# A change to a kernel

A Trainium2 kernel in raw Bass. Each change is traced through the code before it is run; then its result is given, and at the end why.

## The inputs

From the reference program:

~~~python
kernel_name = 'mk_conv_preact_d2_conv_nchw64_r2_cadf5b'
~~~

The reference program's inputs, by name, type and shape:

~~~text
x: float32 [8, 32, 128, 128]
L0_conv_depthwise_weights: float32 [32, 1, 3, 3]
L0_conv_pointwise_weights: float32 [32, 32, 1, 1]
L0_conv_attention_weights: float32 [32, 32]
L0_conv_global_attention_weight: float32 [32, 32]
L1_conv_w_off: float32 [64, 32, 3, 3]
L1_conv_w_conv: float32 [32, 32, 3, 3]
L1_conv_b_conv: float32 [32]
~~~

## The kernel

This version passes the check below. Parts that the changes do not touch are left out, as marked.

~~~python
import concourse.bass as bass
from concourse import mybir
from contextlib import ExitStack
def deformable_preact_kernel(nc, x, dw_w, pw_w, att_w, glob_w, off_w, conv_w, conv_b, out):
    fp32 = mybir.dt.float32
    int32 = mybir.dt.int32
    bf16 = mybir.dt.bfloat16
    ALU = mybir.AluOpType
    ACT = mybir.ActivationFunctionType
    AX = mybir.AxisListType.X
    NB, C, H, W = x.shape
    Q = C
    P = 4 * Q
    BL = H // 4
    WP = W + 2
    HQ, WQ = H // 2, W // 2
    WQP = WQ + 2
    KR = 8
    NK = HQ // KR
    NG = BL // 4
    CH = KR * WQ
    TAPS = 9
    EPS = 1e-5
    DMA = 16
    LOADS, COPIES, QUADS = 4, 2, 16
    A_MOVES, B_MOVES = 16, 2
    STORES = [5, 4]
    NEXT_CONV1 = [[], [0, 1], [2, 3], [4, 5], [6, 7], [], [], []]
    LAST_CONV2 = [[], [], [], [], [0], [1, 2], [3, 4], [5, 6, 7]]
    END_CONV2 = [[], [], [], [], [0, 1], [2, 3], [4, 5], [6, 7]]
    CONV2_GROUPS = [0, 1, 4, 5, 2, 3, 6, 7]
    STORE_AFTER = [6, 8]
    X1_NORM = 5
    CONV2_SETUP = 3
    NEXT_BIAS = 6
    def jobs_behind(i, k):
        jobs = []
        if i + 1 < NB:
            jobs += [("b1", i + 1, 0)] if k == 0 else []
            jobs += [("x1", i + 1, m) for m in NEXT_CONV1[k]]
            jobs += [("bo", i + 1, 0)] if k == NEXT_BIAS else []
        if i >= 1:
            jobs += [("b2", i - 1, 0)] if k == CONV2_SETUP else []
            jobs += [("c2", i - 1, m) for m in (LAST_CONV2 if i + 1 < NB else END_CONV2)[k]]
        return jobs
    job_order = [("b1", 0, 0)] + [("x1", 0, m) for m in range(8)] + [("bo", 0, 0)]
    for image in range(NB):
        for chunk in range(NK):
            job_order += jobs_behind(image, chunk)
    job_order += [("b2", NB - 1, 0)] + [("c2", NB - 1, m) for m in range(8)]
    place = {job: n for n, job in enumerate(job_order)}
    ctx = ExitStack()
    with ctx:
        def sb(name, shape, dt=fp32):
            return ctx.enter_context(nc.sbuf_tensor(name, shape, dt))
        def pb(name, shape):
            return ctx.enter_context(nc.psum_tensor(name, shape, fp32))
        def sem(name):
            return ctx.enter_context(nc.semaphore(name))
        xa = sb("xa", [P, BL, WP])
        xb = sb("xb", [P, BL + 1, WP])
        mapa = sb("mapa", [P, BL, WP])
        mapb = sb("mapb", [P, BL + 1, WP])
        x1a = [sb(f"x1a{n}", [P, BL + 1, WP]) for n in range(3)]
        x1b = sb("x1b", [P, BL, WP])
        x1_quads = sb("x1_quads", [P, HQ + 2, WQP])
        row_diff = [sb(f"row_diff{n}", [P, KR + 1, WQP]) for n in range(2)]
        off_abs = [sb(f"off_abs{n}", [P, 2 * CH]) for n in range(2)]
        other_row = [sb(f"other_row{n}", [P, 3, KR, WQ]) for n in range(2)]
        other_col = [sb(f"other_col{n}", [P, KR, WQ]) for n in range(2)]
        beyond = sb("beyond", [P, 2 * CH], bf16)
        mapped = sb("mapped", [P, HQ, WQ])
        w1_base = sb("w1_base", [P, 3, 2 * C])
        w1 = sb("w1", [P, 3, 2 * C])
        wo_base = sb("wo_base", [P, 3, P])
        wo = [sb(f"wo{n}", [P, 3, P]) for n in range(2)]
        w2_base = sb("w2_base", [P, 3, 2 * C])
        w2 = sb("w2", [P, 3, 2 * C])
        mean_x = sb("mean_x", [P, 1])
        rstd_x = sb("rstd_x", [P, 1])
        mean_1 = [sb(f"mean_1{n}", [P, 1]) for n in range(3)]
        rstd_1 = [sb(f"rstd_1{n}", [P, 1]) for n in range(3)]
        stats_x = sb("stats_x", [P, NG, 6])
        stats_1 = sb("stats_1", [P, NG, 6])
        stats_c = sb("stats_c", [Q, 4, NG, 6])
        mv = sb("mv", [Q, 2])
        var_eps = sb("var_eps", [Q, 1])
        rs = sb("rs", [Q, 1])
        newton = sb("newton", [Q, 1])
        minus_one = sb("minus_one", [P, 1])
        bias_1 = sb("bias_1", [P, 1])
        bias_o = [sb(f"bias_o{n}", [P, 1]) for n in range(2)]
        bias_2 = sb("bias_2", [P, 1])
        conv_b_col = sb("conv_b_col", [P, 1])
        far = [sb(f"far{n}", [P, NK]) for n in range(2)]
        far_image = sb("far_image", [P, NB])
        centre_tap = sb("centre_tap", [P, 2 * C])
        ones = sb("ones", [P, 1])
        is_far = sb("is_far", [1, 1], int32)
# ... lines 100 to 131 left out
        cleared = sem("pads_cleared")
        xa_loaded = [sem(f"xa_loaded{n}") for n in range(2)]
        xb_copied = [sem(f"xb_copied{n}") for n in range(2)]
        x1b_copied = [sem(f"x1b_copied{n}") for n in range(2)]
# ... lines 136 to 152 left out
        b2_ready = sem("b2_ready")
        conv1_done = sem("conv1_done")
        x1_ready = sem("x1_ready")
        off_done = sem("off_done")
# ... lines 157 to 178 left out
        GENERAL_STEPS = 200
        NS = H // 32
        def by_pairs(rows, r0, c0):
            a = rows[:, r0:r0 + 1, c0:c0 + WQ]
            step = list(rows[:, 0:2, 0:1].ap[1])[0]
            return bass.AP(tensor=a.tensor, offset=a.offset,
                           ap=[list(a.ap[0]), [step, 2], [2 * step, KR // 2], [1, WQ]])
        def every_other_3(rows, r0):
            a = rows[:, r0:r0 + 1, 0:WQ]
            step = list(rows[:, 0:2, 0:1].ap[1])[0]
            return bass.AP(tensor=a.tensor, offset=a.offset,
                           ap=[list(a.ap[0]), [1, 3], [2 * step, KR // 2], [1, WQ]])
        HB = BL // 2
        def load_xa(queue, i, half):
            rows = x[i].rearrange("c (b r) w -> c b r w", r=4)
            b = slice(half * HB, half * HB + HB)
            for q in range(4):
                queue.dma_start(xa[Q * q:Q * q + Q, b, 1:W + 1], rows[:, b, q, :]).then_inc(xa_loaded[half], DMA)
        def split(tile):
            return tile.rearrange("p (n j) w -> p n j w", n=2)
        block = ctx.enter_context(nc.Block())
        @block.sync
        def _(sp):
# ... lines 202 to 206 left out
            def wait_apart(sem_, value):
                if not (isinstance(value, int) and value <= 0):
                    sp.wait_ge(sem_, value)
                    sp.sem_inc(sp_step, 1)
            def copy_xb(half):
                b, e = half * HB, half * HB + HB
                sp.dma_start(xb[0:2 * Q, b + 1:e + 1, :], xa[2 * Q:P, b:e, :]).then_inc(xb_copied[half], DMA)
                sp.dma_start(xb[2 * Q:P, b:e, :], xa[0:2 * Q, b:e, :]).then_inc(xb_copied[half], DMA)
            def copy_x1b(par, half):
                b, e = half * HB, half * HB + HB
                sp.dma_start(x1b[0:2 * Q, b:e, :], x1a[par][2 * Q:P, b:e, :]).then_inc(x1b_copied[half], DMA)
                sp.dma_start(x1b[2 * Q:P, b:e, :], x1a[par][0:2 * Q, b + 1:e + 1, :]).then_inc(x1b_copied[half], DMA)
            def move_quads(par, half):
                for wh in range(2):
                    for hh in range(2):
                        p = Q * (2 * wh + hh)
                        c0, c1, d0 = (0, WQ + 1, 1) if wh == 0 else (WQ - 1, W, 0)
                        for q in range(4):
                            mid = 9 if q < 2 else 8
                            lo, hi = (0, mid) if half == 0 else (mid, 17 if q < 2 else 16)
                            if hh == 0 and q == 0:
                                lo = max(lo, 1)
                            if hh == 1 and q == 1:
                                hi = min(hi, 16)
                            sp.dma_start(x1_quads[p:p + Q, 4 * lo + q:4 * (hi - 1) + q + 1:4, d0:d0 + c1 - c0],
                                         x1a[par][Q * q:Q * q + Q, HQ // 4 * hh + lo:HQ // 4 * hh + hi,
                                                  1 + c0:1 + c1]).then_inc(quad_x1[half], DMA)
            def move_mapa(half):
                for q in range(4):
                    for wh in range(2):
                        for hh in range(2):
                            p = Q * (2 * wh + hh)
                            b = HQ // 4 * hh + HQ // 8 * half
                            r = HQ // 2 * half + q
                            sp.dma_start(mapa[Q * q:Q * q + Q, b:b + HQ // 8, 1 + WQ * wh:1 + WQ * wh + WQ],
                                         mapped[p:p + Q, r:r + HQ // 2 - 3:4, :]).then_inc(mapa_moved[half], DMA)
            def copy_mapb(half):
                n = HQ // 8 * WP
                lower = mapa[2 * Q:P, :, :].rearrange("p (h b) w -> p h (b w)", h=2)
                upper = mapa[0:2 * Q, :, :].rearrange("p (h b) w -> p h (b w)", h=2)
                to_lower = mapb[0:2 * Q, 1:BL + 1, :].rearrange("p (h b) w -> p h (b w)", h=2)
                to_upper = mapb[2 * Q:P, 0:BL, :].rearrange("p (h b) w -> p h (b w)", h=2)
                sp.dma_start(to_lower[:, :, n * half:n * half + n], lower[:, :, n * half:n * half + n])\
                  .then_inc(mapb_copied[half], DMA)
                sp.dma_start(to_upper[:, :, n * half:n * half + n], upper[:, :, n * half:n * half + n])\
                  .then_inc(mapb_copied[half], DMA)
            def store(i, par, part):
                image = out[i].rearrange("c (b r) w -> c b r w", r=4)
                b, e = part * HB, part * HB + HB
                for q in range(1, 4):
                    sp.dma_start(image[:, b:e, q - 1, :], x1a[par][Q * q:Q * q + Q, b:e, 1:W + 1])\
                      .then_inc(stored[part], DMA)
                b0, e0 = (1, HB) if part == 0 else (HB, BL)
                sp.dma_start(image[:, b0 - 1:e0 - 1, 3, :], x1a[par][0:Q, b0:e0, 1:W + 1]).then_inc(stored[part], DMA)
                if part == 0:
                    sp.dma_start(image[:, BL - 1:BL, 3, :], x1a[par][0:Q, BL:BL + 1, 1:W + 1])\
                      .then_inc(stored[part], DMA)
            sp.dma_start(w_off_sb, off_w.rearrange("o c a b -> o (c a b)")).then_inc(l1_load, DMA)
            sp.dma_start(w_conv_sb, conv_w.rearrange("o c a b -> o (c a b)")).then_inc(l1_load, DMA)
            for half in range(2):
                load_xa(sp, 0, half)
            for j in range(4):
                sp.dma_start(conv_b_col[Q * j:Q * j + Q, :],
                             conv_b.rearrange("(c o) -> c o", o=1)).then_inc(b_load, DMA)
            sp.wait_ge(cleared, 1)
            for half in range(2):
                sp.wait_ge(xa_loaded[half], LOADS * DMA)
                copy_xb(half)
            sp.wait_ge(conv1_done, 5)
            load_xa(sp, 1, 0)
            sp.wait_ge(x1_ready, 5)
            copy_x1b(0, 0)
            sp.wait_ge(conv1_done, 8)
            load_xa(sp, 1, 1)
            sp.wait_ge(x1_ready, 8)
            copy_x1b(0, 1)
            move_quads(0, 0)
            move_quads(0, 1)
            for half in range(2):
                sp.wait_ge(xa_loaded[half], 2 * LOADS * DMA)
                copy_xb(half)
            for i in range(NB):
                prev, nxt, after = i >= 1, i + 1 < NB, i + 2 < NB
                if prev:
                    sp.wait_ge(off_done, NK * i)
                    copy_x1b(i % 3, 1)
                if i >= 2:
                    sp.wait_ge(out_ready, 8 * (i - 1))
                    store(i - 2, (i - 2) % 3, 1)
                if prev:
                    sp.wait_ge(mapped_ready, NK * i)
                    move_quads(i % 3, 1)
                    if i >= 2:
                        sp.wait_ge(conv2_done, 8 * (i - 1))
                    move_mapa(1)
                    sp.wait_ge(map_pads, i)
                    for half in range(2):
                        sp.wait_ge(mapa_moved[half], A_MOVES * DMA * i)
                        copy_mapb(half)
                if nxt:
                    sp.wait_ge(x1_ready, 8 * (i + 1) + 8)
                    sp.wait_ge(mapped_ready, NK * i + 5)
                    move_quads((i + 1) % 3, 0)
                    copy_x1b((i + 1) % 3, 0)
                if after:
                    for half in range(2):
                        sp.wait_ge(xa_loaded[half], LOADS * DMA * (i + 3))
                        copy_xb(half)
                sp.wait_ge(mapped_ready, NK * i + 4)
                if prev:
                    sp.wait_ge(conv2_done, 8 * (i - 1) + 4)
                else:
                    sp.wait_ge(s_setup["dve"], 6)
                move_mapa(0)
                if prev:
                    sp.wait_ge(out_ready, 8 * (i - 1) + STORE_AFTER[0])
                    store(i - 1, (i - 1) % 3, 0)
            sp.wait_ge(mapped_ready, NK * NB)
            sp.wait_ge(conv2_done, 8 * (NB - 1))
            move_mapa(1)
            sp.wait_ge(map_pads, NB)
            for half in range(2):
                sp.wait_ge(mapa_moved[half], A_MOVES * DMA * NB)
                copy_mapb(half)
            sp.wait_ge(out_ready, 8 * (NB - 1))
            store(NB - 2, (NB - 2) % 3, 1)
            for part in range(2):
                sp.wait_ge(out_ready, 8 * (NB - 1) + STORE_AFTER[part])
                store(NB - 1, (NB - 1) % 3, part)
            for part in range(2):
                sp.wait_ge(stored[part], STORES[part] * DMA * NB)
            sp.wait_ge(is_far_ready, 1)
            with sp.If(sp.value_load(is_far[0:1, 0:1], min_val=0, max_val=1) != 0):
                with sp.Fori(0, NB) as b:
                    v = b + NB
                    wait_apart(conv1_done, 8 * v)
                    wait_apart(off_done, NK * v)
                    for half in range(2):
                        load_xa(sp, b, half)
                    for half in range(2):
                        wait_apart(xa_loaded[half], LOADS * DMA * (v + 1))
                        copy_xb(half)
                    wait_apart(x1_ready, 8 * v + 8)
                    for half in range(2):
                        copy_x1b(0, half)
                    wait_apart(conv2_done, 8 * v)
                    wait_apart(map_pads, v + 1)
                    for k in range(NK):
                        for band in range(NS):
                            wait_apart(source_used, NK * NS * b + NS * k + band + 1)
                            for q in range(4):
                                for r in range(4):
                                    first = 8 * band + (r + 1) // 4
                                    sp.dma_start(source[Q * q:Q * q + Q, r:32:4, :],
                                                 x1a[0][Q * ((r + 1) % 4):Q * ((r + 1) % 4) + Q,
                                                        first:first + 8, 1:W + 1]).then_inc(source_loaded, DMA)
                        if k % 4 == 3:
                            wait_apart(mapped_ready, NK * v + k + 1)
                            move_mapa(k // 4)
                            wait_apart(mapa_moved[k // 4], A_MOVES * DMA * (v + 1))
                            copy_mapb(k // 4)
                    wait_apart(out_ready, 8 * v + 8)
# ... lines 369 to 373 left out
        def _(pe):
# ... lines 375 to 382 left out
            def transpose_l1_weights():
                pe.wait_ge(s_setup["dve"], 5)
                for t in range(TAPS):
                    nc.tensor.matmul(off_ps[0][:, 64 * t:64 * t + 64],
                                     off_rep[:, t, :, :].rearrange("p r c -> p (r c)"), ident, start=True, stop=True)
                for t in range(TAPS):
                    last = nc.tensor.matmul(off_ps[1][:, 32 * t:32 * t + 32],
                                            conv_rep[:, t, :, :].rearrange("p r c -> p (r c)"), ident[0:32, 0:32],
                                            start=True, stop=True)
                last.then_inc(s_setup["pe"], 1)
            def conv_group(bank, weights, rows_b, rows_a, g):
                b0 = 4 * g if g else 1
                n0 = 0 if g else W
                last = None
                for kx in range(3):
                    nc.tensor.matmul(bank[0:64, n0:4 * W], weights[:, kx, :], rows_b[:, b0:4 * g + 4, kx:kx + W],
                                     start=(kx == 0), stop=(kx == 2))
                    last = nc.tensor.matmul(bank[64:128, :], weights[:, kx, :], rows_a[:, 4 * g:4 * g + 4, kx:kx + W],
                                            start=(kx == 0), stop=(kx == 2))
                if g == 0:
                    for kx in range(3):
                        nc.tensor.matmul(bank[32:64, 0:W], weights[:, kx, C:2 * C], rows_b[:, 0, kx:kx + W],
                                         start=(kx == 0), stop=(kx == 2))
                        last = nc.tensor.matmul(bank[0:32, 0:W], weights[:, kx, 0:C], rows_b[:, BL, kx:kx + W],
                                                start=(kx == 0), stop=(kx == 2))
                return last
            def mean_sum(bank, col, weights, mean):
                last = None
                for t in range(2):
                    for kx in range(3):
                        last = nc.tensor.matmul(bank[64 * t:64 * t + 64, col:col + 1], weights[:, kx, :], mean[:, :],
                                                start=(kx == 0), stop=(kx == 2))
                return last
            def bank(job):
                n = place[job]
                if n >= 3:
                    kind, i, m = job_order[n - 3]
                    if kind == "x1":
                        pe.wait_ge(x1_ready, 8 * i + m + 1)
                    elif kind == "c2":
                        pe.wait_ge(out_ready, 8 * i + m + 1)
                    elif kind == "b1":
                        pe.wait_ge(b1_ready, i + 1)
                    elif kind == "bo":
                        pe.wait_ge(bo_ready, i + 1)
                    else:
                        pe.wait_ge(b2_ready, i + 1)
                return c_ps[n % 3]
            def conv1_bias(i, ps):
                pe.wait_ge(w1_ready, i + 1)
                mean_sum(ps, 0, w1, mean_x).then_inc(b1_summed, 1)
            def conv1(i, m, ps):
                if m == 0:
                    pe.wait_ge(x_pads, i + 1)
                conv_group(ps, w1, xb, xa, m).then_inc(conv1_done, 1)
            def offsets_bias(i, wpar, par, ps):
                pe.wait_ge(wo_ready, i + 1)
                for kx in range(3):
                    last = nc.tensor.matmul(ps[:, 0:1], wo[wpar][:, kx, :], mean_1[par][:, :],
                                            start=(kx == 0), stop=(kx == 2))
                last.then_inc(bo_summed, 1)
            def conv2_bias(i, par, ps):
                pe.wait_ge(w2_ready, i + 1)
                mean_sum(ps, 0, w2, mean_1[par]).then_inc(b2_summed, 1)
            def conv2(i, m, ps):
                if m == 0:
                    for half in range(2):
                        pe.wait_ge(mapa_moved[half], A_MOVES * DMA * (i + 1))
                        pe.wait_ge(mapb_copied[half], B_MOVES * DMA * (i + 1))
                conv_group(ps, w2, mapb, mapa, CONV2_GROUPS[m]).then_inc(conv2_done, 1)
            def job_of(job):
                kind, i, m = job
                ps = bank(job)
                if kind == "b1":
                    conv1_bias(i, ps)
                elif kind == "x1":
                    conv1(i, m, ps)
                elif kind == "bo":
                    offsets_bias(i, i % 2, i % 3, ps)
                elif kind == "b2":
                    conv2_bias(i, i % 3, ps)
                else:
                    conv2(i, m, ps)
            def offsets(wpar, par, k):
                for n, rows in enumerate((x1a[par], x1b)):
                    for kx in range(3):
                        last = nc.tensor.matmul(off_ps[k % 2][:, CH * n:CH * n + CH], wo[wpar][:, kx, :],
                                                rows[:, 4 * k:4 * k + 4, kx:kx + W], start=(kx == 0), stop=(kx == 2))
                last.then_inc(off_done, 1)
# ... lines 472 to 489 left out
            with pe.If(pe.value_load(is_far[0:1, 0:1], min_val=0, max_val=1) != 0):
                with pe.Fori(0, NB) as b:
                    v = b + NB
                    conv1_bias(v, c_ps[2])
                    for m in range(NG):
                        if m >= 2:
# ... lines 496 to 510 left out
        def _(act):
# ... lines 512 to 515 left out
            def fill(rows, mean):
                shape = [rows.shape[0]] + list(rows.shape[1:])
                value = mean
                for _ in shape[2:]:
                    value = value.unsqueeze(2)
                return act.activation(rows, value.broadcast_to(shape), ACT.Copy)
            def pad_x(i):
                act.wait_ge(x_mean, i + 1)
                for half in range(2):
                    act.wait_ge(xb_copied[half], COPIES * DMA * (i + 1))
                fill(xa[:, :, 0:WP:WP - 1], mean_x[:, :])
                fill(xb[:, :, 0:WP:WP - 1], mean_x[:, :])
                fill(xb[0:2 * Q, 0, 1:W + 1], mean_x[0:2 * Q, :])
                fill(xb[2 * Q:P, BL, 1:W + 1], mean_x[2 * Q:P, :]).then_inc(x_pads, 1)
            def pad_x1(i, par, half):
                act.wait_ge(x1_mean, i + 1)
                act.wait_ge(x1b_copied[half], COPIES * DMA * (i + 1))
                mean = mean_1[par]
                b, e = half * BL // 2, (half + 1) * BL // 2
                if half == 0:
                    fill(x1a[par][:, 0:BL // 2, 0:WP:WP - 1], mean[:, :])
                    fill(x1a[par][0:Q, 0, 1:W + 1], mean[0:Q, :])
                else:
                    fill(x1a[par][:, BL // 2:BL, 0:WP:WP - 1], mean[:, :])
                    fill(x1b[3 * Q:P, BL - 1, 1:W + 1], mean[3 * Q:P, :])
                fill(x1b[:, b:e, 0:WP:WP - 1], mean[:, :]).then_inc(x1_pads, 1)
            def pad_map(i, par):
                act.wait_ge(x1_mean, i + 1)
                if not (isinstance(i, int) and i == 0):
                    act.wait_ge(conv2_done, 8 * i)
                else:
                    act.wait_ge(s_setup["dve"], 6)
                mean = mean_1[par]
                fill(mapa[:, :, 0:WP:WP - 1], mean[:, :])
                fill(mapb[0:2 * Q, 0, :], mean[0:2 * Q, :])
                fill(mapb[2 * Q:P, BL, :], mean[2 * Q:P, :]).then_inc(map_pads, 1)
            def conv1_bias(i, ps):
                act.wait_ge(b1_summed, i + 1)
                if not (isinstance(i, int) and i == 0):
                    act.wait_ge(x1_ready, 8 * i)
                nc.scalar.activation(bias_1[:, :], ps[:, 0:1], ACT.Identity, bias=mean_x[:, :],
                                     scale=-1.0).then_inc(b1_ready, 1)
            def x1_group(i, par, m, reuse, ps):
                if m == 0:
                    act.wait_ge(b1_ready, i + 1)
                if reuse and m % 4 == 0:
                    act.wait_ge(stored[m // 4], STORES[m // 4] * DMA * (i - 2))
                act.wait_ge(conv1_done, 8 * i + m + 1)
                if m == 0:
                    nc.scalar.activation(x1a[par][0:Q, BL, 1:W + 1], ps[0:Q, 0:W], ACT.Identity,
                                         bias=bias_1[0:Q, :])
                nc.scalar.activation(x1a[par][:, 4 * m:4 * m + 4, 1:W + 1],
                                     ps[:, :].rearrange("p (b w) -> p b w", b=4),
                                     ACT.Identity, bias=bias_1[:, :]).then_inc(x1_ready, 1)
            def offset_biases(i, par, ps):
                served = max(i - 1, 0) if isinstance(i, int) else i
                if not (isinstance(i, int) and served == 0):
                    act.wait_ge(parts_ready, NK * served)
                    act.wait_ge(off_used, NK * served)
                act.wait_ge(bo_summed, i + 1)
                act.activation(bias_o[par][:, 0:1], ps[:, 0:1], ACT.Copy, scale=-1.0).then_inc(bo_ready, 1)
            def conv2_bias(i, ps):
                act.wait_ge(b2_summed, i + 1)
                if isinstance(i, int) and i == 0:
                    act.wait_ge(b_load, 4 * DMA)
                else:
                    act.wait_ge(out_ready, 8 * i)
                act.activation(bias_2[:, :], ps[:, 0:1], ACT.Identity, bias=conv_b_col[:, :],
                               scale=-1.0).then_inc(b2_ready, 1)
            def offset_parts(i, k):
                n = k % 2
                g = NK * i + k
                if g >= 2:
                    act.wait_ge(mapped_ready, g - 1)
                act.wait_ge(diff_ready, g + 1)
                for odd in range(2):
                    act.activation(other_row[n][:, :, KR // 2 * odd:KR // 2 * odd + KR // 2, :],
                                   every_other_3(row_diff[n], odd), ACT.Copy)
                act.activation(split(other_col[n][:, :, :]), by_pairs(x1_quads, KR * k + 1, 0), ACT.Copy)
                if k == 0:
                    act.wait_ge(bo_ready, i + 1)
                act.wait_ge(off_done, g + 1)
                if g >= 1:
                    act.wait_ge(row_selected, g)
                act.activation(down_ps[:, :], off_ps[n][:, 0:2 * CH:2], ACT.Relu,
                               bias=bias_o[i % 2][:, 0:1]).then_inc(parts_ready, 1)
                act.activation(off_abs[n][:, :], off_ps[n][:, :], ACT.Abs, bias=bias_o[i % 2][:, 0:1]).then_inc(abs_ready, 1)
                act.wait_ge(abs_ready, g + 1)
                act.activation(off_ps[n][:, 1:2 * CH:2], off_ps[n][:, 1:2 * CH:2], ACT.Relu,
                               bias=bias_o[i % 2][:, 0:1]).then_inc(cols_ready, 1)
            def sum_far(i, k):
                g = NK * i + k
                act.wait_ge(abs_ready, g + 1)
                if g >= 1:
                    act.wait_ge(beyond_ready, g)
                act.activation(beyond[:, :], off_abs[k % 2][:, :], ACT.Relu,
                               bias=minus_one[:, :], accum_out=far[i % 2][:, k:k + 1]).then_inc(beyond_ready, 1)
            def clamp(i, part):
                act.wait_ge(quad_x1[part], QUADS * DMA * (i + 1))
                lo, hi = (0, HQ // 2 + 2) if part == 0 else (HQ // 2 + 2, HQ + 2)
                dst, src = (0, 1) if part == 0 else (HQ + 1, HQ)
                for q in ((0, 2) if part == 0 else (1, 3)):
                    d0 = 1 - q // 2
                    act.activation(x1_quads[Q * q:Q * q + Q, dst, d0:d0 + WQ + 1],
                                   x1_quads[Q * q:Q * q + Q, src, d0:d0 + WQ + 1], ACT.Copy).then_inc(clamped, 1)
                act.wait_ge(clamped, 8 * i + 4 * part + 2)
                act.activation(x1_quads[0:64, lo:hi, 0:1], x1_quads[0:64, lo:hi, 1:2], ACT.Copy).then_inc(clamped, 1)
                act.activation(x1_quads[64:128, lo:hi, WQ + 1:WQ + 2], x1_quads[64:128, lo:hi, WQ:WQ + 1],
                               ACT.Copy).then_inc(clamped, 1)
            def bank(*job):
                return c_ps[place[job] % 3]
            pad_x(0)
            conv1_bias(0, bank("b1", 0, 0))
            for m in range(NG):
                x1_group(0, 0, m, False, bank("x1", 0, m))
            pad_x1(0, 0, 0)
            pad_x1(0, 0, 1)
            offset_biases(0, 0, bank("bo", 0, 0))
            clamp(0, 0)
            for i in range(NB):
                prev, nxt = i >= 1, i + 1 < NB
                for k in range(NK):
                    offset_parts(i, k)
                    if nxt and k == 0:
                        pad_x(i + 1)
                        conv1_bias(i + 1, bank("b1", i + 1, 0))
                    if prev and k == CONV2_SETUP:
                        conv2_bias(i - 1, bank("b2", i - 1, 0))
                    groups = NEXT_CONV1[k] if nxt else []
                    for m in groups[:1]:
                        x1_group(i + 1, (i + 1) % 3, m, i + 1 >= 3, bank("x1", i + 1, m))
                    sum_far(i, k)
                    for m in groups[1:]:
                        x1_group(i + 1, (i + 1) % 3, m, i + 1 >= 3, bank("x1", i + 1, m))
                    if i + 2 < NB and k in (2, 4):
                        act.wait_ge(conv1_done, 8 * (i + 1) + 2 * k)
                        load_xa(act, i + 2, k // 2 - 1)
                    if prev and k == 0:
                        pad_map(i - 1, (i - 1) % 3)
                        pad_x1(i, i % 3, 1)
                    if k == 1:
                        clamp(i, 1)
                    if nxt and k == NEXT_BIAS:
                        offset_biases(i + 1, (i + 1) % 2, bank("bo", i + 1, 0))
                if nxt:
                    pad_x1(i + 1, (i + 1) % 3, 0)
                    clamp(i + 1, 0)
            pad_map(NB - 1, (NB - 1) % 3)
            conv2_bias(NB - 1, bank("b2", NB - 1, 0))
            act.wait_ge(is_far_ready, 1)
            with act.If(act.value_load(is_far[0:1, 0:1], min_val=0, max_val=1) != 0):
                with act.Fori(0, NB) as b:
                    v = b + NB
                    for part in range(2):
                        act.wait_ge(stored[part], STORES[part] * DMA * v)
                    pad_x(v)
                    conv1_bias(v, c_ps[2])
                    for m in range(NG):
                        x1_group(v, 0, m, False, c_ps[m % 2])
                    pad_x1(v, 0, 0)
                    pad_x1(v, 0, 1)
                    offset_biases(v, 0, c_ps[2])
                    act.wait_ge(bo_ready, v + 1)
                    for k in range(NK):
                        act.wait_ge(off_done, NK * v + k + 1)
                        act.wait_ge(mapped_ready, NK * v + k)
                        for a in range(2):
                            d = off_ps[k % 2][:, a:2 * CH:2].rearrange("p (h w) -> p h w", h=KR)
                            last = act.activation(coord[:, a, :, :], d, ACT.Identity, bias=bias_o[0][:, 0:1])
                        last.then_inc(off_used, 1)
                        if k == 0:
                            pad_map(v, 0)
                    conv2_bias(v, c_ps[2])
                    act.wait_ge(off_used, NK * v + NK)
                    act.sem_inc(parts_ready, NK)
        @block.gpsimd
        def _(pool):
            pool.memset(ident, 0.0).then_inc(pool_step, 1)
            pool.memset(centre_tap[:, :], 0.0).then_inc(pool_step, 1)
            pool.memset(minus_one[:, :], -1.0)
            pool.memset(ones[:, :], 1.0)
            pool.wait_ge(pool_step, 2)
            pool.affine_select(out=ident, in_=ident, compare_op=ALU.not_equal, fill=1.0, base=0,
                               pattern=[[-1, 64]], channel_multiplier=1).then_inc(s_setup["pool"], 1)
            pool.affine_select(out=centre_tap[:, :], in_=centre_tap[:, :], compare_op=ALU.not_equal, fill=1.0,
                               base=-Q, pattern=[[-1, 2 * C]], channel_multiplier=1).then_inc(s_setup["pool"], 1)
            for n in range(3):
                pool.memset(x1a[n][:, :, 0:WP:WP - 1], 0.0)
                pool.memset(x1a[n][:, BL, 1:W + 1], 0.0)
            pool.memset(xa[:, :, 0:WP:WP - 1], 0.0).then_inc(cleared, 1)
            pool_step_base = 2
            steps = [0]
            def step(ins):
                steps[0] += 1
                ins.then_inc(pool_step, 1)
            def settle():
                pool.wait_ge(pool_step, pool_step_base + steps[0])
            def row_steps(i, k):
                n = k % 2
                pool.wait_ge(clamped, 8 * i + (4 if k < 4 else 8))
                if NK * i + k >= 2:
                    pool.wait_ge(row_selected, NK * i + k - 1)
                pool.tensor_tensor(row_diff[n][:, :, :], x1_quads[:, KR * k + 1:KR * k + KR + 2, :],
                                   x1_quads[:, KR * k:KR * k + KR + 1, :], ALU.subtract).then_inc(diff_ready, 1)
            row_steps(0, 0)
            row_steps(0, 1)
            for i in range(NB):
                for k in range(NK):
# ... lines 724 to 736 left out
                    settle()
                    if i >= 1 and k % 4 == 0:
                        pool.wait_ge(mapa_moved[k // 4], A_MOVES * DMA * i)
                    pool.tensor_tensor(by_pairs(mapped, KR * k, 0), split(side), split(column),
# ... lines 741 to 758 left out
        def _(dve):
            steps = [0]
            base = [0]
            def step(ins):
                steps[0] += 1
                return ins.then_inc(dve_step, 1)
            def settle(apart=False):
                dve.wait_ge(dve_step, base[0] + steps[0])
                if apart:
                    dve.sem_inc(dve_step, 1)
                    steps[0] += 1
# ... lines 770 to 801 left out
            def copy_l1_weights():
                dve.wait_ge(l1_load, 2 * DMA)
                for r in range(4):
                    step(dve.tensor_copy(off_rep[:, :, r, :], w_off_sb.rearrange("p (c t) -> p t c", t=TAPS)))
                    step(dve.tensor_copy(conv_rep[:, :, r, :], w_conv_sb.rearrange("p (c t) -> p t c", t=TAPS)))
                settle()
                dve.sem_inc(s_setup["dve"], 1)
# ... lines 809 to 844 left out
            def x_stats(i, half):
                dve.wait_ge(xa_loaded[half], LOADS * DMA * (i + 1))
                for g in range(NG // 2 * half, NG // 2 * (half + 1)):
                    step(dve.bn_stats(stats_x[:, g, :], xa[:, 4 * g:4 * g + 4, 1:W + 1]))
            def x_norm(i):
                settle()
                if not (isinstance(i, int) and i == 0):
                    dve.wait_ge(x1_ready, 8 * i)
                norm(stats_x, mean_x, rstd_x)
                dve.sem_inc(x_mean, 1)
                step(dve.tensor_scalar(w1[:, :, :], w1_base[:, :, :], rstd_x[:, :], None, ALU.mult))
                settle()
                dve.tensor_tensor(w1[:, 1, :], w1[:, 1, :], centre_tap[:, :], ALU.add).then_inc(w1_ready, 1)
            def x1_stats(i, par, m):
                dve.wait_ge(x1_ready, 8 * i + m + 1)
                step(dve.bn_stats(stats_1[:, m, :], x1a[par][:, 4 * m:4 * m + 4, 1:W + 1]))
            def x1_norm(i, wpar, par):
                settle()
                norm(stats_1, mean_1[par], rstd_1[par])
                dve.sem_inc(x1_mean, 1)
                dve.tensor_scalar(wo[wpar][:, :, :], wo_base[:, :, :], rstd_1[par][:, :], None, ALU.mult)\
                   .then_inc(wo_ready, 1)
            def prepare_conv2(i, par):
                if not (isinstance(i, int) and i == 0):
                    dve.wait_ge(conv2_done, 8 * i)
                dve.tensor_scalar(w2[:, :, :], w2_base[:, :, :], rstd_1[par][:, :], None, ALU.mult)\
                   .then_inc(w2_ready, 1)
            def add_group(i, par, m, ps):
                g = CONV2_GROUPS[m]
                rows = x1a[par][:, 4 * g:4 * g + 4, 1:W + 1]
                if m == 0:
                    dve.wait_ge(b2_ready, i + 1)
                dve.wait_ge(conv2_done, 8 * i + m + 1)
                if m == 0:
                    last_row = x1a[par][0:Q, BL, 1:W + 1]
                    dve.scalar_tensor_tensor(last_row, ps[0:Q, 0:W], bias_2[0:Q, :], last_row, ALU.add, ALU.add)
                dve.scalar_tensor_tensor(rows, ps[:, :].rearrange("p (b w) -> p b w", b=4), bias_2[:, :],
                                         rows, ALU.add, ALU.add).then_inc(out_ready, 1)
            def deform(i, k):
                n = k % 2
                g = NK * i + k
                r0 = KR * k
                rows = down_ps[:, :].bitcast(int32)
                cols = off_ps[n][:, 1:2 * CH:2].bitcast(int32).rearrange("p (h w) -> p h w", h=KR)
                side = other_col[n][:, :, :]
                down = off_ps[n][:, 0:2 * CH:2]
                own = other_row[n][:, 1, :, :].rearrange("p h w -> p (h w)")
                beside = other_row[n][:, 0, :, :].rearrange("p h w -> p (h w)")
                dve.wait_ge(parts_ready, g + 1)
                for odd in range(2):
                    last = dve.copy_predicated(other_row[n][:, :, KR // 2 * odd:KR // 2 * odd + KR // 2, :],
                                               bass.AP(tensor=rows.tensor, offset=rows.offset + CH // 2 * odd,
                                                       ap=[list(rows.ap[0]), [0, 3], [WQ, KR // 2], [1, WQ]]),
                                               every_other_3(row_diff[n], odd + 1))
                last.then_inc(row_selected, 1)
                dve.wait_ge(cols_ready, g + 1)
                step(dve.copy_predicated(split(side), split(cols), by_pairs(x1_quads, r0 + 1, 2)))
                dve.wait_ge(row_selected, g + 1)
                dve.copy_predicated(other_row[n][:, 0, :, :], cols, other_row[n][:, 2, :, :]).then_inc(col_selected, 1)
                step(dve.scalar_tensor_tensor(own, down, bias_o[i % 2][:, :], own, ALU.add, ALU.mult))
                dve.wait_ge(col_selected, g + 1)
                settle()
                dve.scalar_tensor_tensor(beside, down, bias_o[i % 2][:, :], beside, ALU.add, ALU.mult).then_inc(off_used, 1)
            def bank(*job):
                return c_ps[place[job] % 3]
            copy_l1_weights()
            for half in range(2):
                x_stats(0, half)
            x_norm(0)
            for m in range(NG):
                x1_stats(0, 0, m)
                if m == 4:
                    lay_out_l1_weights()
            x1_norm(0, 0, 0)
            for half in range(2):
                x_stats(1, half)
            x_norm(1)
            for i in range(NB):
                prev, nxt, after = i >= 1, i + 1 < NB, i + 2 < NB
                for k in range(NK):
                    if k == X1_NORM and nxt:
                        x1_norm(i + 1, (i + 1) % 2, (i + 1) % 3)
                    if k == CONV2_SETUP and prev:
                        prepare_conv2(i - 1, (i - 1) % 3)
                    if k == 2 and prev:
                        dve.wait_ge(beyond_ready, NK * i)
                        step(dve.reduce_max(far_image[:, i - 1:i], far[(i - 1) % 2][:, :], AX))
                    deform(i, k)
                    if nxt:
                        for m in NEXT_CONV1[k]:
                            x1_stats(i + 1, (i + 1) % 3, m)
                    if prev:
                        for m in (LAST_CONV2 if nxt else END_CONV2)[k]:
                            add_group(i - 1, (i - 1) % 3, m, bank("c2", i - 1, m))
                    if after and k == 5:
                        x_stats(i + 2, 0)
                    if after and k == 6:
                        x_stats(i + 2, 1)
                        x_norm(i + 2)
            prepare_conv2(NB - 1, (NB - 1) % 3)
            for m in range(8):
                add_group(NB - 1, (NB - 1) % 3, m, bank("c2", NB - 1, m))
            dve.wait_ge(beyond_ready, NK * NB)
            dve.reduce_max(far_image[:, NB - 1:NB], far[(NB - 1) % 2][:, :], AX).then_inc(far_ready, 1)
            dve.wait_ge(far_summed, 1)
            dve.reduce_max(far_image[0:1, 0:1], c_ps[0][0:1, 0:NB], AX).then_inc(far_ready, 1)
            dve.wait_ge(far_ready, 2)
            dve.tensor_scalar(is_far[:, :], far_image[0:1, 0:1], 0.0, None, ALU.is_gt).then_inc(is_far_ready, 1)
            def hat(c, source_index, at):
                dve.tensor_scalar(neg_hat[:, :, :], c, source_index, None, ALU.subtract).then_inc(hat_step, 1)
                dve.wait_ge(hat_step, at + 1)
                dve.scalar_tensor_tensor(dist[:, :, :], neg_hat[:, :, :], -1.0, neg_hat[:, :, :],
                                         ALU.mult, ALU.max).then_inc(hat_step, 1)
                dve.wait_ge(hat_step, at + 2)
                dve.tensor_scalar(neg_hat[:, :, :], dist[:, :, :], -1.0, 0.0, ALU.add, ALU.min).then_inc(hat_step, 1)
                dve.wait_ge(hat_step, at + 3)
            def general_chunk(b, k):
                v = b + NB
                total = by_pairs(mapped, KR * k, 0)
                dve.wait_ge(off_used, NK * v + k + 1)
                if k % 4 == 0:
                    dve.wait_ge(mapa_moved[k // 4], A_MOVES * DMA * v)
                step(dve.tensor_tensor(coord[:, :, :, :], coord[:, :, :, :], grid[:, :, :, :], ALU.add))
                settle()
                step(dve.tensor_scalar(coord[:, 0, :, :], coord[:, 0, :, :], float(KR * k), 0.0, ALU.add, ALU.max))
                step(dve.tensor_scalar(coord[:, 1, :, :], coord[:, 1, :, :], 0.0, float(W - 1), ALU.max, ALU.min))
                settle()
                step(dve.tensor_scalar(coord[:, 0, :, :], coord[:, 0, :, :], float(H - 1), None, ALU.min))
                step(dve.memset(total, 0.0))
                settle()
                for band in range(NS):
                    dve.wait_ge(source_loaded, 16 * DMA * (NK * NS * b + NS * k + band + 1))
                    step(dve.memset(dist[:, 0:1, 0:1], 0.0))
                    with dve.Fori(0, 32) as row:
                        at_row = (((b * NK + k) * NS + band) * 32 + row) * (4 * W + 6) + 1
                        dve.wait_ge(hat_step, at_row)
                        dve.memset(row_sum, 0.0).then_inc(hat_step, 1)
                        with dve.Fori(0, W) as col:
                            at = at_row + 1 + col * 4
                            dve.wait_ge(hat_step, at)
                            hat(coord[:, 1, :, :], index[:, bass.ds(col, 1)], at)
                            dve.scalar_tensor_tensor(row_sum, neg_hat[:, :, :], source[:, row, bass.ds(col, 1)],
                                                     row_sum, ALU.mult, ALU.add).then_inc(hat_step, 1)
                        at_end = at_row + 1 + 4 * W
                        dve.wait_ge(hat_step, at_end)
                        hat(coord[:, 0, :, :], index[:, bass.ds(row + 32 * band, 1)], at_end)
                        dve.tensor_tensor(term, neg_hat[:, :, :], row_sum, ALU.mult).then_inc(hat_step, 1)
                        dve.wait_ge(hat_step, at_end + 4)
                        dve.tensor_tensor(total, total, split(term), ALU.add).then_inc(hat_step, 1)
                    dve.wait_ge(hat_step, (((b * NK + k) * NS + band) * 32 + 32) * (4 * W + 6) + 1)
                    dve.sem_inc(source_used, 1)
# ... lines 996 to 1020 left out
_INS = ['x', 'L0_conv_depthwise_weights', 'L0_conv_pointwise_weights', 'L0_conv_attention_weights',
        'L0_conv_global_attention_weight', 'L1_conv_w_off', 'L1_conv_w_conv', 'L1_conv_b_conv']
_OUTS = [((8, 32, 128, 128), 'float32')]
def kernel(**inputs):
# ... lines 1025 to 1030 left out
    for name in _INS:
        a = _np.ascontiguousarray(inputs[name])
        arrays[f"in_{name}_dram"] = a
        args.append(nc.dram_tensor(f"in_{name}_dram", a.shape, _mybir.dt.from_np(a.dtype), kind="ExternalInput").ap())
    for i, (shape, dtype) in enumerate(_OUTS):
        dt = _mybir.dt.from_np(_np.dtype(dtype))
        args.append(nc.dram_tensor(f"out_{i}_dram", shape, dt, kind="ExternalOutput").ap())
    deformable_preact_kernel(nc, *args)
    r = _run(nc, [arrays], core_ids=[0])
    return r.results[0]["out_0_dram"]
~~~

## The check

Each version is built for the chip and then run in the instruction-level simulator with its race detector on. The run must end, and the outputs must be finite and agree with the reference within bounds. A version can fail by a data race, a semaphore race, a deadlock, NaN or inf, wrong values, a read of memory that it has not written, or a refusal by the build. The simulator fills memory that was never written with NaN and refuses most reads of bytes that still belong to an earlier tile. The race detector takes semaphore waits and drains, with what follows from them, as order. Queue order serves between TensorE's matmuls and transposes, except in the row-tile case below; on another engine it does not order a compute instruction's write after an earlier compute instruction's read, whatever the distance. It also counts as data races, when nothing orders them, two engines on one PSUM bank and 32-partition quadrant, reads included; two matmuls from different row tiles of one tiling mode into one bank and quadrant; and two Pool instructions in which different Q7 cores both read or both write the same 16 partitions, the cores being counted from each operand's start partition. A wait on an engine's compute instruction covers its earlier compute instructions. Most reads of SBUF or PSUM bytes last written under another tensor's name are refused, padding included.

## Change 1, to the kernel above

~~~diff
--- before.py
+++ after.py
@@ -25,23 +25,29 @@
     LOADS, COPIES, QUADS = 4, 2, 16
     A_MOVES, B_MOVES = 16, 2
     STORES = [5, 4]
-    NEXT_CONV1 = [[], [0, 1], [2, 3], [4, 5], [6, 7], [], [], []]
+    FIRST_CONV1 = [[], [0, 1], [2, 3], [4, 5], [6, 7], [], [], []]
+    NEXT_CONV1 = [[0, 1], [2, 3], [4, 5], [6, 7], [], [], [], []]
     LAST_CONV2 = [[], [], [], [], [0], [1, 2], [3, 4], [5, 6, 7]]
     END_CONV2 = [[], [], [], [], [0, 1], [2, 3], [4, 5], [6, 7]]
     CONV2_GROUPS = [0, 1, 4, 5, 2, 3, 6, 7]
     STORE_AFTER = [6, 8]
-    X1_NORM = 5
     CONV2_SETUP = 3
     NEXT_BIAS = 6
+    def conv1_groups(i, k):
+        if i + 1 >= NB:
+            return []
+        return (NEXT_CONV1 if i else FIRST_CONV1)[k]
     def jobs_behind(i, k):
         jobs = []
         if i + 1 < NB:
-            jobs += [("b1", i + 1, 0)] if k == 0 else []
-            jobs += [("x1", i + 1, m) for m in NEXT_CONV1[k]]
+            jobs += [("b1", 1, 0)] if i == 0 and k == 0 else []
+            jobs += [("x1", i + 1, m) for m in conv1_groups(i, k)]
             jobs += [("bo", i + 1, 0)] if k == NEXT_BIAS else []
         if i >= 1:
             jobs += [("b2", i - 1, 0)] if k == CONV2_SETUP else []
             jobs += [("c2", i - 1, m) for m in (LAST_CONV2 if i + 1 < NB else END_CONV2)[k]]
+        if i + 2 < NB and k == NK - 1:
+            jobs += [("b1", i + 2, 0)]
         return jobs
     job_order = [("b1", 0, 0)] + [("x1", 0, m) for m in range(8)] + [("bo", 0, 0)]
     for image in range(NB):
@@ -303,15 +309,15 @@
                     for half in range(2):
                         sp.wait_ge(mapa_moved[half], A_MOVES * DMA * i)
                         copy_mapb(half)
+                if after:
+                    for half in range(2):
+                        sp.wait_ge(xa_loaded[half], LOADS * DMA * (i + 3))
+                        copy_xb(half)
                 if nxt:
                     sp.wait_ge(x1_ready, 8 * (i + 1) + 8)
                     sp.wait_ge(mapped_ready, NK * i + 5)
                     move_quads((i + 1) % 3, 0)
                     copy_x1b((i + 1) % 3, 0)
-                if after:
-                    for half in range(2):
-                        sp.wait_ge(xa_loaded[half], LOADS * DMA * (i + 3))
-                        copy_xb(half)
                 sp.wait_ge(mapped_ready, NK * i + 4)
                 if prev:
                     sp.wait_ge(conv2_done, 8 * (i - 1) + 4)
@@ -636,20 +642,23 @@
                 prev, nxt = i >= 1, i + 1 < NB
                 for k in range(NK):
                     offset_parts(i, k)
-                    if nxt and k == 0:
-                        pad_x(i + 1)
-                        conv1_bias(i + 1, bank("b1", i + 1, 0))
+                    if i == 0 and k == 0:
+                        pad_x(1)
+                        conv1_bias(1, bank("b1", 1, 0))
+                    if i + 2 < NB and k == NK - 1:
+                        pad_x(i + 2)
                     if prev and k == CONV2_SETUP:
                         conv2_bias(i - 1, bank("b2", i - 1, 0))
-                    groups = NEXT_CONV1[k] if nxt else []
+                    groups = conv1_groups(i, k)
                     for m in groups[:1]:
                         x1_group(i + 1, (i + 1) % 3, m, i + 1 >= 3, bank("x1", i + 1, m))
                     sum_far(i, k)
                     for m in groups[1:]:
                         x1_group(i + 1, (i + 1) % 3, m, i + 1 >= 3, bank("x1", i + 1, m))
-                    if i + 2 < NB and k in (2, 4):
-                        act.wait_ge(conv1_done, 8 * (i + 1) + 2 * k)
-                        load_xa(act, i + 2, k // 2 - 1)
+                    for half in range(2):
+                        if i + 2 < NB and 4 * half + 3 in groups:
+                            act.wait_ge(conv1_done, 8 * (i + 1) + 4 * half + 4)
+                            load_xa(act, i + 2, half)
                     if prev and k == 0:
                         pad_map(i - 1, (i - 1) % 3)
                         pad_x1(i, i % 3, 1)
@@ -660,6 +669,8 @@
                 if nxt:
                     pad_x1(i + 1, (i + 1) % 3, 0)
                     clamp(i + 1, 0)
+                if i + 2 < NB:
+                    conv1_bias(i + 2, bank("b1", i + 2, 0))
             pad_map(NB - 1, (NB - 1) % 3)
             conv2_bias(NB - 1, bank("b2", NB - 1, 0))
             act.wait_ge(is_far_ready, 1)
@@ -922,7 +933,7 @@
             for i in range(NB):
                 prev, nxt, after = i >= 1, i + 1 < NB, i + 2 < NB
                 for k in range(NK):
-                    if k == X1_NORM and nxt:
+                    if nxt and k and 7 in conv1_groups(i, k - 1):
                         x1_norm(i + 1, (i + 1) % 2, (i + 1) % 3)
                     if k == CONV2_SETUP and prev:
                         prepare_conv2(i - 1, (i - 1) % 3)
@@ -931,14 +942,14 @@
                         step(dve.reduce_max(far_image[:, i - 1:i], far[(i - 1) % 2][:, :], AX))
                     deform(i, k)
                     if nxt:
-                        for m in NEXT_CONV1[k]:
+                        for m in conv1_groups(i, k):
                             x1_stats(i + 1, (i + 1) % 3, m)
                     if prev:
                         for m in (LAST_CONV2 if nxt else END_CONV2)[k]:
                             add_group(i - 1, (i - 1) % 3, m, bank("c2", i - 1, m))
-                    if after and k == 5:
+                    if after and k == (4 if i else 5):
                         x_stats(i + 2, 0)
-                    if after and k == 6:
+                    if after and k == (5 if i else 6):
                         x_stats(i + 2, 1)
                         x_norm(i + 2)
             prepare_conv2(NB - 1, (NB - 1) % 3)
~~~

### Trace

1. Hunks in order.
 - Constants: `FIRST_CONV1` keeps the old schedule for i = 0. `NEXT_CONV1` puts groups 0..7 of image i+1 in chunks 0..3 for i ≥ 1. `X1_NORM` goes.
 - `jobs_behind`: "b1" of image 1 stays at (0,0). "b1" of image i+2 moves to the end of chunk 7 of image i. The new `NEXT_CONV1` changes `place`, hence the banks `c_ps[n % 3]`.
 - SP: `copy_xb` for image i+2 now stands before the wait for `x1_ready, 8*(i+1)+8`.
 - ACT: `pad_x(i+2)` at k = 7, `conv1_bias(i+2)` after `pad_x1`/`clamp`, and `load_xa` right after group 3 and group 7.
 - DVE: `x1_norm` goes one chunk after group 7. `x_stats`/`x_norm` of i+2 run at k = 4, 5 for i ≥ 1.

2. SP order against ACT, i = 0. `copy_xb` needs `xa_loaded[half] >= 64*3`. ACT issues image 2's half 0 after group 3 (k = 2, `conv1_done >= 12`) and half 1 after group 7 (k = 4, `conv1_done >= 16`). In the passing code the loads came at k = 2 and 4 with waits 12 and 16: the same. Could SP block something ACT needs before k = 4? At i = 0 SP then waits `x1_ready 16`, `mapped_ready 5`; ACT through k = 4 needs `mapped_ready` from Pool, `row_steps` (`clamped` 8 for k ≥ 4) and `quad_x1[1] >= 256`, met by `move_quads(0,1)` in the prologue. Nothing waits on the later SP work. Closed for i = 0.

3. SP for i ≥ 1, for example i = 1. Before `copy_xb` stand `copy_x1b(1,1)`, `move_quads(1,1)`, `move_mapa(1)` with `mapped_ready 8`, `map_pads 1`, `mapa_moved`, `copy_mapb`. `map_pads 1` comes from ACT's `pad_map(0,0)` at i = 1, k = 0, after groups 0, 1. `clamp(1,1)` at k = 1 needs `quad_x1[1]`, which SP moved before any i = 1 wait. Next SP waits `xa_loaded[0] >= 256`: ACT issues it at k = 1 after group 3, needing `conv1_done >= 20`; half 1 at k = 3 after group 7 with 24. These need PE's conv1 groups of image 2 during chunks 0..3.
 Then SP needs `x1_ready 24` (k = 3) and `mapped_ready 13` (chunk 4 of image 1), then `move_mapa(0)` with `conv2_done 4`. For i = 1 the c2 jobs of image 0 start at k = 4 on `mapa_moved[0]`, moved during i = 0. Hence PE is not held by this SP portion.

4. Does conv1 of image i+1 in chunk 0 have its inputs? At i = 1, image 2's conv1 needs `x_pads 3`, from `pad_x(2)` at i = 0, k = 7. That needs `x_mean 3` (DVE `x_norm(2)` at i = 0, k = 6) and `xb_copied` 96 per half, which SP issues after load half 1 at k = 4. `w1_ready 3` comes from `x_norm(2)`. `conv1_bias` on PE for b1 of image 2 sits in PE's job order at the end of chunk 7, and PE waits `w1_ready`.

5. w1 overwrite. `x_norm(i+2)` waits `x1_ready >= 8*(i+2)`, all groups of image i+1 evicted, so conv1 of i+1 is done and `mean_x`, `w1` have no PE reader left. ACT's `pad_x` reads of `mean_x` and `conv1_bias`'s `bias=mean_x[:, :]` precede those x1 evictions on ACT, covered by the wait. For i = 1 at k = 5: needs 24, met by k = 3 groups on ACT. Closed.

6. xa overwrite. `load_xa(act, i+2, 0)` writes blocks 0..15 (BL = 32, HB = 16) after groups 0..3 are done; group 4 reads `rows_a` from block 16 and `rows_b` from block 16 of xb. Group 0's extra uses `rows_b[:, BL]`, xb only. Readers of xa: PE (covered by `conv1_done`), DVE `x_stats(i+1)` (its result precedes `w1_ready`, which PE waited on) and SP `copy_xb(i+1)` (precedes `pad_x` and thus `x_pads`); ACT `fill` only writes it (columns 0 and 129 only, disjoint from 1..128). Pad columns stay. Closed.

7. xb overwrite. `copy_xb(half 0)` for i+2 previously followed `x1_ready 8*(i+1)+8`; now only `xa_loaded[0]`. The lower copy writes xb[0:64, 1:17], the upper writes xb[64:128, 0:16], full width. Readers still pending: groups 4..7 of image i+1, with `rows_b[:, 4g:4g+4]` starting at block 16.
 - Group 4 therefore reads xb[:, 16:20] on all 128 partitions, including xb[0:64, 16], and the half 0 copy writes b+1:e+1 = 1..16.
 - Row 16 of the lower partitions is written by half 0 and read by group 4.
 - `xa_loaded[0] >= 64*(i+3)` is implied only by loads issued after `conv1_done >= 8*(i+1)+4`, that is groups 0..3. Group 4 is the fifth.
 Does anything else order it? In the SP loop at i = 0, `copy_xb(0)` comes straight after the loads, with no prior wait for `conv1_done 13`. Group 4 for i = 0 runs at k = 3, while half 0 is loaded at k = 2.
 At i = 0, `prev` is false, so SP reaches `wait_ge(xa_loaded[0], 192)` directly. The load is issued when `conv1_done >= 12`; a fixed cost near 2 µs, then SP copies. Group 4 waits for bank release and PE's order behind offset matmuls. Nothing printed orders group 4's read before the DMA write.

8. Check of the prologue: there SP waits `conv1_done, 5` before `load_xa(sp, 1, 0)`, one group more than 4, and the copies of image 1 come after `conv1_done 8`. In the earlier loop `x1_ready 8*(i+1)+8` stood before `copy_xb`, which covered group 4. The removed order is exactly that guard. The half 1 copy writes xb[0:64, 17:33] and xb[64:128, 16:32], but after `conv1_done` 8 via the load: safe.

9. Is the half 0 copy held by something else? Its source is `xa[64:128, 0:16]`, and the only wait is `xa_loaded[0]`. For i ≥ 1, earlier SP waits are `mapped_ready 8i`, `map_pads i` and `mapa_moved`. `map_pads i` is incremented on ACT at k = 0, after groups 0, 1 of image i+1, so not group 4 either. ACT's load of half 0 for i ≥ 1 comes at k = 1 after group 3's eviction, while group 4 belongs to chunk 2. Unordered there too.

10. If the timing happened to let the copy land first, group 4 would read image i+2's row as well as pass unordered. A race detector working from semaphores needs no such overlap: PE's read of xb[0:64, 16] and the SP DMA write share no chain. The write at xb row 16 also carries columns 0 and 129, read through kx = 0 and 2.

11. Remaining places, briefly.
 - Pads: `pad_x(i+2)` fills xb columns after `xb_copied`, and readers of the old pads finished by `load` of half 1 (`conv1_done` all). Closed.
 - `bias_1`: ACT `conv1_bias(i+2)` waits `x1_ready 8*(i+2)`, covering earlier readers.
 - Banks: `place` drives PE and consumers alike, and PE waits for the job three earlier. b1 of image i+2 follows c2 m = 7 of image i−1; its consumer on ACT waits only for earlier work. The following x1 of chunk 0 needs b1's release, which ACT gives before image i+1's chunk 0.
 - PE's blocks 472 to 489 are left out, so where PE runs `jobs_behind` against `offsets` is not seen.
 - x1a reuse: `x1_group` for image i+1 ≥ 3 waits `stored[0] >= 5*16*(i-2+1)`, i.e. image i−2. At i = 2, m = 4 in chunk 2 needs `stored[1]` of image 0, from `store(0, 0, 1)` near the top of SP's i = 2, on `out_ready 8`, finished by DVE at i = 1, k = 7. No cycle.
 - `x1_norm` at k = 4 for i ≥ 1 precedes `bo` at k = 6, and `mean_1[(i+1)%3]` has had its last reader, `conv2_bias(i-2)`, long before.

12. Weighing: no deadlock shows, and space and operands do not change. The fault is the moved `copy_xb`, whose half 0 copy writes xb[0:64, 16] while group 4 of conv1 may still have to read it. It holds at i = 0 already and repeats for each `after` image. Wrong values could follow, but the missing order is met first. Forecast: a data race on xb.

Verdict before the run: it fails with a data race (chance of passing: 6 in 100).

### Result

The version failed with a data race.

~~~text
RaceCondition: Single-core race (core 0)
WRITE(xb) without proper synchronization with prior op READ(xb) which is PE instruction #145, but this WRITE is only synchronized with PE instructions through #138. The current op is SDMA packets on HWDGE queue of SP (qSPDynamicHW) engines 0,1,2,3,4,5,6,7,8,9,10,11,12,13,14,15 (#73 on engine 0).
Prior Instruction I-1855 :  PE Matmult wait:S[x1_ready]>=10 out=[dt.float32@c_ps0_set:[[512, 64], [1, 512]]] in=[dt.float32@xb_set+2080:[[4290, 128], [130, 4], [1, 128]], dt.float32@w1_set:[[192, 128], [1, 64]]] start_tensor_calc=True stop_tensor_calc=False tile_size=(128, 64) tile_position=(0, 0) 
Current Instruction I-135 :  SP DMACopy wait:S[xa_loaded0]>=192 out=[dt.float32@xb_set+130:[[4290, 64], [1, 2080]]] in=[dt.float32@xa_set+266240:[[4160, 64], [1, 2080]]] queue=qSPDynamicHW mode=Copy oob_is_err=True cce_op=AluOpType.bypass single_packet=False ant_dge_precooked=False  update:S[xb_copied0]+=16
~~~

## Trying a fix

Step 7 found it. At `i = 0` the SP copy waits only `xa_loaded0 >= 192`. PE #145, with `x1_ready>=10`, is image 1's group 4; its offset 2080 is row 16 of `xb`, and SP is ordered only through #138. `conv1_done` must reach `8 * (i + 1) + 5` first.

~~~diff
--- before.py
+++ after.py
@@ -311,4 +311,5 @@
                         copy_mapb(half)
                 if after:
+                    sp.wait_ge(conv1_done, 8 * (i + 1) + 5)
                     for half in range(2):
                         sp.wait_ge(xa_loaded[half], LOADS * DMA * (i + 3))
~~~

The new wait counts group 4 of image i+1, the last reader of row 16; groups 5 to 7 start at row 20. Half 1 is loaded only after all eight groups. No new cycle should arise: the second copy in the same loop already depends on `conv1_done` at `8 * (i + 1) + 8`. The remaining risk is a fault hidden behind this one, perhaps in the earlier schedule or in PE lines left out. Chance of passing: 87 in 100.

The patched version passed the check.

The run confirms that the added `conv1_done` wait removes the reported race and leaves no other fault that the check finds; the patched version was not run on a chip. It cures the fault. It gives up only the overlap of the half 0 copy with group 4: the copy still precedes the wait for `x1_ready`, as the change intended. Half 1 loses nothing, since its load already follows group 7.

## Why change 1 failed

The deciding rule is the check's: a DMA's write needs order, from semaphore waits or drains, after every compute instruction's earlier read of the same bytes, and a load that follows groups 0 to 3 gives none after group 4. Before the change `sp.wait_ge(x1_ready, 8 * (i + 1) + 8)` stood above these lines. The Trainium skill, on the page "Trainium Architecture — The Big Picture", calls unsynced concurrent access to the same memory a real hazard, so a chip could give wrong sums (not run).

The trace in hindsight. Step 7 decided it, and step 8 found the lost guard in the diff.

Step 2's "Nothing waits on the later SP work" holds only for what ACT does through k = 4: at k = 7 `pad_x(2)` waits for `xb_copied` 96, and after the chunks `clamp(1, 0)` waits for `quad_x1[0]` 512.

Step 3 is false in "which SP moved before any i = 1 wait": `move_quads(1, 1)` follows `off_done` 8 and `mapped_ready` 8 inside i = 1. Its "start at k = 4 on `mapa_moved[0]`" is short: conv2 group 0 waits for both halves of `mapa_moved` and `mapb_copied`, and half 1 moves in SP's i = 1, so PE's conv2 of image 0 does wait for SP work of i = 1.

Step 4 is false for half 0 where it says that SP issues the copies "after load half 1 at k = 4": the half 0 copy waits only for the half 0 load, which ACT issues at k = 2.

Step 9's list of earlier SP waits leaves out `off_done` and, from i = 2, `out_ready` and `conv2_done`; none of these follows group 4 of image i+1.

Step 11 is false in "The following x1 of chunk 0 needs b1's release": PE waits for the job three earlier, so group 2, in chunk 1, is the first to wait for that bank; in chunk 0 only ACT's eviction of group 0 waits for `b1_ready`, for its bias. Step 11 left PE's loop open, its lines being left out. The patched version's pass shows no deadlock in the simulator.

To carry over. When a copy is moved ahead of a wait, list every earlier access that the wait covered, find what still orders each, and compute the shifted row range of each half: a half copy offset by one row reaches the first row of the next half's readers.
